# A change to a kernel

A Trainium2 kernel in raw Bass for eight cores. Each change is traced through the code before it is run; then its result is given, and at the end why.

## The inputs

From the reference program:

~~~python
kernel_name = 'mk_macaron_d1_jaxref_r4_af1aa5'
~~~

The reference program's inputs, by name, type and shape, before any split over the cores:

~~~text
L0_attn_x: float32 [16, 1024, 256]
L0_attn_norm_w: float32 [256]
L0_attn_w_in: float32 [256, 1024]
L0_attn_conv_w: float32 [512, 1, 4]
L0_attn_conv_b: float32 [512]
L0_attn_w_x: float32 [512, 48]
L0_attn_w_dt: float32 [16, 512]
L0_attn_b_dt: float32 [512]
L0_attn_A_log: float32 [512, 16]
L0_attn_D: float32 [512]
L0_attn_w_out: float32 [512, 256]
L0_ffn_w_gate: float32 [704, 256]
L0_ffn_w_up: float32 [704, 256]
L0_ffn_w_down: float32 [256, 704]
~~~

## The kernel

This version passes the check below. Parts that the changes do not touch are left out, as marked.

~~~python
import numpy as np
import concourse.bass as bass
from concourse import mybir
from contextlib import ExitStack
F32 = mybir.dt.float32
ALU = mybir.AluOpType
ACT = mybir.ActivationFunctionType
AX = mybir.AxisListType
P = 128
CORES = 8
SEQS, L, D = 2, 1024, 256
UT = 512
NU = SEQS * L // UT
PER_SEQ = L // UT
UK = UT // P
DI, NS, TAPS = 512, 16, 4
RANK = 16
FF = 704
BLK = 16
KD = D // P
ND = DI // P
FK = -(-FF // P)
BANK = 512
# ... lines 24 to 30 stand in the diff
TO_STEP = float(2 ** 22)
LEAST = 1.25 * TO_STEP
SIXTH_UP = float(np.float32((1.0 / 6.0) * (1.0 + 2.0 ** -22)))
UNSCALE = (1.0 / (6.0 * SIXTH_UP)) ** 2
TINY = 1e-12
ROW_B, ROW_C, ROW_DT = 0, NS, 2 * NS
ROWS = 3 * NS
FFN1, MIX, FFN2 = range(3)
# ... lines 39 to 45 stand in the diff
          ("PE", "ACT"): 197, ("PE", "DVE"): 197, ("PE", "PE"): 0, ("PE", "POOL"): 272, ("PE", "SP"): 200,
          ("POOL", "ACT"): 100, ("POOL", "DVE"): 167, ("POOL", "PE"): 200, ("POOL", "POOL"): 102, ("POOL", "SP"): 67,
          ("SP", "ACT"): 100, ("SP", "DVE"): 100, ("SP", "PE"): 100, ("SP", "POOL"): 100, ("SP", "SP"): 50}
CARRY_GROUPS = [range(0, NS // 2), range(NS // 2, NS)]
GROUPS = {(which, u): [range(UK)] for which in (FFN1, MIX, FFN2) for u in range(NU)}
GROUPS[MIX, 0] = [range(k, k + 1) for k in range(UK)]
GROUPS[FFN2, NU - 1] = [range(0, UK // 2), range(UK // 2, UK)]
BY_SCALAR = [(which, u) for which, u in GROUPS if u > 0 and which != FFN2 or u + 1 < NU and which == FFN2]
CHUNK = FF // 2
CHUNKS = FF // CHUNK
GU_PIECES = [(c, up) for c in range(CHUNKS) for up in range(2)]
GU_END = len(GU_PIECES) - 1
DOWN_PIECES = [(0, FK // 2), (FK // 2, FK)]
WEIGHTS = {"gate": [(0, BANK // P), (BANK // P, FK)], "up": [(0, BANK // P), (BANK // P, FK)], "down": [(0, D // P)]}
# ... lines 60 to 65 left out
def schedule():
    steps, last_of, on_port = {}, {}, set()
    def step(engine, ns, name, *args, after=(), follows=(), kind=None, lag=0):
        key = (engine, name, *args)
        if engine == "POOL" and name not in ("load", "add_up") or engine == "DVE" and (name in PORT_STEPS or PORT_PARTS.intersection(args)):
            on_port.add(key)
        kind = (engine, name, kind)
        before = {k: HOP_NS[k[0], engine] for k in after if not any(isinstance(n, int) and n < 0 for n in k)}
        if kind in last_of:
            before.setdefault(last_of[kind], 0)
        for k in follows:
# ... lines 77 to 83 stand in the diff
                          (("up", 1), 1100, 7000), (("down", 0), 550, 10000), ((1,), 550, 12000), ((2,), 550, 13500),
                          ((3,), 550, 15000), (("small",), 17500, 5500)):
        step("SP", ns, "load", *part, lag=lag)
    step("POOL", 1500, "load")
    for n, (w, tiles) in enumerate(WEIGHTS.items()):
        last_of_before = [("DVE", "weight", v, len(WEIGHTS[v]) - 1, "subtract") for v in list(WEIGHTS)[:n][-1:]]
        share = lambda ns, p: 70 + ns * (tiles[p][1] - tiles[p][0]) * (FF if w == "down" else D) // (FK * D)
        before = {p: [("SP", "load", w, p)] for p in range(len(tiles))}
        for part, ns in (("largest", 1600), ("scale", 50), ("inverse", 600), ("divide", 1600)):
# ... lines 93 to 119 left out
    for i, (which, u, k) in enumerate(TILES):
# ... lines 121 to 138 left out
        step("PE", 221, "x_turn", i, after=[("POOL", "x_step", i, "rescale"), ("PE", "gate_up", i - 1, GU_END),
                                            ("DVE", "ffn_out", i - 3)] + [("ACT", "weight", "gate", 1, "place")] * (i == 0))
        step("ACT", 312, "x_turn", i, after=[("PE", "x_turn", i)])
        def h_step(engine, ns, part, *after, chunk=None):
            step(engine, ns, "h_step", i, part, *(() if chunk is None else (chunk,)), kind=part, after=after)
        for piece, (c, up) in enumerate(GU_PIECES):
            last = ("up" if up else "silu", c - 1) if c else ("up" if up else "silu", CHUNKS - 1)
# ... lines 146 to 153 stand in the diff
        h_step("DVE", 350, "inverse", h("scale"))
        h_step("DVE", 800, "divide", h("inverse"), ("PE", "h_turn_rest", i - 2))
        h_step("ACT", 718, "size", h("divide"))
        h_step("DVE", 800, "add", ("ACT", "h_step", i, "size"))
        h_step("DVE", 800, "subtract", h("add"))
        h_step("POOL", 1386, "rescale", h("subtract"))
        step("PE", 434, "h_turn", i, after=[("POOL", "h_step", i, "rescale"), ("ACT", "x_turn", min(i + 2, NTILES - 1)),
# ... lines 161 to 164 left out
        for piece in range(len(DOWN_PIECES)):
# ... lines 166 to 170 left out
    def use(name, *args, parts, readers, bank=MIX_BANK, also=()):
        free_no, free = last_on.get(bank, (0, ("ACT", "weight", "down", 0, "place")))
        uses[(name, *args)] = (len(uses), free_no, bank)
        tensors = [("PE", name, *args, p) for p in range(len(parts))]
        for p, (ns, after) in enumerate(parts):
            step("PE", ns, name, *args, p, after=[*after, free], follows=tensors[:p][-1:] or last_use[:1] * (last_use[0] is not None))
        before = tensors[-1]
        for engine, ns in readers:
            same = engine == readers[-1][0] == last_use[1][0]
            step(engine, ns, name, *args, after=[before, *also], follows=last_use[1:] * same)
            before = (engine, name, *args)
        last_on[bank] = len(uses), before
        last_use[:] = tensors[-1], before
    def mixer_start(u):
# ... lines 185 to 212 left out
        use("turn_c", u, parts=[(150, [("ACT", "project_x", u), ("ACT", "term", NS * (u - 1) - 1, UK - 1)])],
            readers=[("ACT", 160)], bank=next_bank())
        for d in range(ND):
            use("project_dt", u, d, parts=[(856, [("ACT", "project_x", u), ("ACT", "term", NS * (u - 1) - 1, UK - 1)])],
                readers=[("ACT", 1190)], bank=next_bank())
# ... lines 218 to 238 left out
        if u == 0:
            banks[:] = [MIX_BANK, *TURNED]
        for d in range(ND):
            use("skip", u, d, parts=[(940, [])], readers=[("ACT", 527)], bank=next_bank(), also=[("POOL", "add_up", NS * u - NTERM)])
        step("SP", 100, "skip_out", u, after=[("ACT", "skip", u, ND - 1)], lag=4000)
    sp = lambda u, k: ("DVE" if u == 0 or k == 0 else "POOL", "softplus", u, k)
    product = lambda u, half=1: ("DVE", "delta_u", u, half) if u == 0 else ("POOL", "delta_u", u)
# ... lines 246 to 252 stand in the diff
                readers=[("DVE", 600)], bank=bank)
        if u + 1 < NU:
            for d in range(ND):
                gate(d)
                gated(d)
        else:
            for d in range(ND):
                gate(d)
            banks = [*TURNED, *DECAY_BANKS, MIX_BANK]
            for d in range(ND):
                gated(d, banks[d % len(banks)])
        for k2 in range(UK // 2):
# ... lines 265 to 271 stand in the diff
            if n >= NB:
                fetch(m)
            for half in range(2):
                step("POOL", 2350, "feed", m, half, after=[("SP", "b_fetch", m), product(u, half), ("PE", "turn_h", m - NST, UK - 1)] +
                     [("ACT", "carry", m - NST)] * ((m - NST) // NS % PER_SEQ + 1 < PER_SEQ))
                if u % PER_SEQ:
                    step("POOL", 200, "carry_in", m, half, after=[("POOL", "feed", m, half),
                                                                 ("POOL", "first_state", u, [n in g for g in CARRY_GROUPS].index(True))])
            for half in range(2):
# ... lines 281 to 283 left out
                         after=[sp(u, half if u == 0 else 1), ("DVE", "scan", c // ND, c % ND * 2 // ND), ("DVE", "clear_first")])
                step("DVE", 2210, "scan", m, half, after=[("ACT", "decay", m, d), ("POOL", "carry_in" if u % PER_SEQ else "feed", m, half)])
            if u % PER_SEQ + 1 < PER_SEQ:
                step("ACT", 100, "carry", m, after=[("DVE", "scan", m, 1)])
            for k in range(UK):
                t = UK * m + k - len(TURNED)
                step("PE", 470, "turn_h", m, k, after=[("DVE", "scan", m, 1), ("ACT", "term", t // UK, t % UK)] + [("ACT", "skip", 0, ND - 1)] * (t < 0))
# ... lines 291 to 297 stand in the diff
        if u + 1 < NU:
            mixer_start(u + 1)
        mixer_end(u)
    nexts, needs = {k: [] for k in steps}, {k: [] for k in steps}
    for key, (_, _, before) in steps.items():
        for k, hop in before.items():
# ... lines 304 to 314 stand in the diff
        ready = lambda c: max(c[0], port_free) if c[2] in on_port else c[0]
        while len(starts) < len(steps):
            now, _, e = min((max(free[e], min(map(ready, w))), max(free[e], min(w)[0]), e) for e, w in waiting.items() if w)
            chosen = min((c for c in waiting[e] if ready(c) <= now + PATIENCE_NS), key=lambda c: c[1:])
# ... lines 319 to 325 stand in the diff
            for k, delay in nexts[key]:
                at[k] = max(at[k], free[e] + delay)
# ... lines 328 to 342 stand in the diff
    for name, *args in order:
        if name in parts:
            parts[name](*args)
def macaron_kernel(nc, x, norm_w, w_in, conv_w, conv_b, w_x, w_dt, b_dt, a_log, d_skip, w_out,
                   w_gate, w_up, w_down, out):
    with ExitStack() as ctx:
        sb = lambda name, shape, dt=F32: ctx.enter_context(nc.sbuf_tensor(name, shape, dt))
        tokens = sb("tokens", [P, NU * UK, D])
        xnT = sb("xnT", [P, 2, KD, UT])
        delta = sb("delta", [P, 2, ND, UT])
        du = sb("du", [P, 2, ND, UT])
        terms = sb("terms", [P, NTERM, UK, DI])
        csb = sb("csb", [P, 2, UK, 2 * NS])
        xl_xn_f = sb("xl_xn_f", [P, ND, UT])
        conv_in = sb("conv_in", [P, ND, TAPS - 1 + UT])
# ... lines 358 to 364 stand in the diff
        b_sb = sb("b_sb", [P, NB, UT])
        carry_sb = sb("carry_sb", [P, ND, NS])
        first_decay = sb("first_decay", [P, ND, NS])
        b_rows = nc.dram_tensor("b_rows", (NU, NS, UT), F32, kind="Internal").ap()
# ... lines 369 to 375 stand in the diff
        hqT = sb("hqT", [P, FK, P])
        XB, HB = D // BLK, FF // BLK
        x_scale, x_inv, x_abs = sb("x_scale", [P, 2, XB]), sb("x_inv", [P, XB]), sb("x_abs", [P, XB])
        h_scale, h_abs = sb("h_scale", [P, 2, HB]), sb("h_abs", [P, HB])
        wgu = sb("wgu", [P, KD, 2 * FF])
        wd = sb("wd", [P, FK, D])
        win = sb("win", [P, KD, 2 * DI])
# ... lines 383 to 402 left out
        gate_bank, up_bank, b3 = bank(0), bank(1), bank(3)
        decay = bank(DECAY_BANKS[0], NDEC).rearrange("p (b t) -> p b t", t=BANK)
        names = """x_in_0 x_in_1 x_in_2 x_in_3 stored loaded gate_in_0 gate_in_1 up_in_0 up_in_1 down_in_0 rows_cleared ident_done
# ... lines 406 to 409 left out
            term_done skipped added_0 added_1 y_in tanh_z_done
            x_normed xq_step x_scaled x_size x_rounded xq_done xqT_ps xqT_sb gate_done gu_done tanh_g_done silu_done h_done h_step
            h_scaled h_size h_rounded hq_done hqT_ps hqT_sb down_ps ffn_done""".split()
        S = {n: ctx.enter_context(nc.semaphore(n)) for n in names}
        V, A, G, T = nc.vector, nc.scalar, nc.gpsimd, nc.tensor
        flat = lambda ap: ap.rearrange("p a b -> p (a b)")
        unit = lambda u: tokens[:, u * UK:(u + 1) * UK, :]
# ... lines 417 to 423 stand in the diff
        rest = FF - n_full * P
        FG, FD = FK * D, D // P * FF
        raws = {"gate": flat(delta[:, 0])[:, 0:FG], "up": flat(du[:, 0])[:, 0:FG], "down": terms.rearrange("p n k d -> p (n k d)")[:, 0:FD]}
        w_tile = lambda name, i: raws[name][:, i * D:(i + 1) * D]
        mag_w = flat(state[:, 0])[:, 0:FG]
        WB = FG // BLK
        abs_w, scale_w, inv_w = ({name: flat(state[:, 1])[:, (3 * n + k) * WB:(3 * n + k + 1) * WB] for k, name in enumerate(raws)}
                                 for n in range(3))
        GU_W = {"gate": (0, 0, 0.5 * UNSCALE), "up": (4, FF, UNSCALE)}
        DOWN_AT = 4
        def grid_ops(src, dst, mag, absmax, scale, inv, n):
            return dict(
# ... lines 436 to 439 left out
                add=lambda: V.scalar_tensor_tensor(dst, mag, LEAST, dst, ALU.max, ALU.add),
                subtract=lambda: V.scalar_tensor_tensor(dst, mag, LEAST, dst, ALU.max, ALU.subtract),
            )
        order, uses = schedule()
# ... lines 444 to 454 left out
        def norm_no(which, u, k):
            before = [w for w in GROUPS if norm_of(w[0]) == norm_of(which) and w < (which, u)]
            return sum(len(GROUPS[w]) for w in before) + [k in group for group in GROUPS[which, u]].index(True)
        def stats_no(which, u, group):
            before = [w for w in GROUPS if norm_of(w[0]) == norm_of(which) and w not in BY_SCALAR and w < (which, u)]
# ... lines 460 to 466 left out
        freed = lambda *use: (S["bank_free"], uses[use][0] + 1)
        mix_bank = lambda *use: bank(uses[use][2])
        SP_RESTS = 3
        delta_no = lambda u, half=1: half + 1 if u == 0 else u + 2
# ... lines 471 to 486 left out
        with nc.Block() as block:
            @block.sync
            def _(sp):
                def load(what, piece=None):
                    def feed_forward(name, w):
                        first, end = WEIGHTS[name][piece]
                        full = min(end, n_full)
                        sp.dma_start(raws[name][:, first * D:full * D].rearrange("p (i k) -> p i k", k=D),
                                     w[first * P:full * P, :].rearrange("(i p) k -> p i k", p=P))\
                            .then_inc(S[f"{name}_in_{piece}"], 16)
                        if end > n_full:
                            sp.dma_start(w_tile(name, n_full)[0:rest, :], w[n_full * P:FF, :])\
                                .then_inc(S[f"{name}_in_{piece}"], 16)
                    def tokens_in(u):
                        b, at = u // PER_SEQ, u % PER_SEQ * UT
# ... lines 502 to 524 left out
                def b_out(u):
                    sp.wait_ge(*freed("project_x", u))
                    sp.dma_start(b_rows[u], xd[ROW_B:ROW_B + NS, :]).then_inc(S["b_out"], 16)
                def b_fetch(m):
                    if m % NS == 0:
                        sp.wait_ge(S["b_out"], 16 * (m // NS + 1))
                    if m >= NB:
                        sp.wait_ge(S["drive_done"], 2 * (m - NB + 1))
                    sp.dma_start(b_sb[:, m % NB, :], b_rows[m // NS, m % NS].partition_broadcast(P))\
                        .then_inc(b_in(m)[0], 16)
                def ffn_out(i):
                    which, u, k = TILES[i]
                    if which == FFN2:
                        sp.wait_ge(S["ffn_done"], i + 1)
                        b, at = u // PER_SEQ, u % PER_SEQ * UT + k * P
                        sp.dma_start(out[b, at:at + P, :], unit(u)[:, k, :]).then_inc(S["stored"], 16)
                def skip_out(u):
                    sp.wait_ge(*freed("skip", u, ND - 1))
                    sp.dma_start(y_rows[u, 0], flat(terms[:, TERMS * u % NTERM])).then_inc(S["skipped"], 16)
                def y_in(u):
                    sp.wait_ge(S["delta_done"], delta_no(min(u + 1, NU - 1)))
# ... lines 546 to 549 left out
                sp.wait_ge(S["stored"], 16 * NU * UK)
            @block.gpsimd
            def _(g):
# ... lines 553 to 562 left out
                def weight(name, p, part):
                    if part == "rescale":
                        g.wait_ge(S["weights_q"], piece_steps[name, p, "subtract"])
# ... lines 566 to 568 left out
                def stats(which, u, group):
                    k = GROUPS[which, u][group]
                    no, of, k = norm_no(which, u, k[0]), norm_of(which), slice(k[0], k[-1] + 1)
                    mean, variance = mv[:, which, u, k, 0], mv[:, which, u, k, 1]
                    if (which, u) in BY_SCALAR:
                        g.wait_ge(S["stat_sums"], sums_no[which, u, group, 1])
                        G.tensor_scalar(variance, variance, 1.0 / D, LN_EPS, ALU.mult, ALU.add)\
                            .then_inc(S["rstd_done_" + of], 1)
                    else:
                        g.wait_ge(S["stats_done_" + of], stats_no(which, u, group) + 1)
                        G.tensor_scalar(mean, mean, -1.0, None, ALU.mult)
                        G.tensor_scalar(variance, variance, LN_EPS, None, ALU.add)\
                            .then_inc(S["rstd_done_" + of], 1)
                    g.wait_ge(S["rstd_done_" + of], 3 * no + 1)
                    G.tensor_tensor(rstd[:, which, u, k], variance, m_half[:, k], ALU.pow)\
                        .then_inc(S["rstd_done_" + of], 1)
                    g.wait_ge(S["rstd_done_" + of], 3 * no + 2)
                    G.tensor_tensor(mean, mean, rstd[:, which, u, k], ALU.mult)\
                        .then_inc(S["rstd_done_" + of], 1)
# ... lines 588 to 595 left out
                def keep_resid(u):
                    g.wait_ge(S["xl_done"], UK * (u + 1))
                    G.tensor_tensor(unit(u), unit(u), xl, ALU.add).then_inc(S["resid_done"], 1)
                def softplus(u, k):
                    if k == 1 and u:
                        g.wait_ge(S["sp_step"], 2 * u)
                        G.tensor_tensor(ln_sb[:, :, :], e_sb, ln_sb[:, :, :], ALU.subtract).then_inc(S["sp_rest"], 1)
# ... lines 603 to 605 left out
                def delta_u(u, half=None):
                    if u == 0:
                        return
                    g.wait_ge(S["delta_done"], delta_no(u))
                    g.wait_ge(S["u_done"], ND * (u + 1))
                    G.tensor_tensor(du[:, u % 2], delta[:, u % 2], u_act[:, :, :], ALU.mult).then_inc(S["du_done"], 1)
                def feed(m, half):
                    u, of = m // NS, slice(half * ND // 2, (half + 1) * ND // 2)
                    g.wait_ge(S["du_done"], delta_no(u, half))
                    if half == 0:
                        g.wait_ge(*b_in(m))
                        if m >= NST:
                            g.wait_ge(S["hT_ps"], UK * (m - NST + 1))
                            if seq_goes_on((m - NST) // NS):
                                g.wait_ge(S["carry_done"], carry_no(m - NST))
# ... lines 621 to 626 left out
                def add_up(m):
# ... lines 628 to 632 left out
                    if n == 0:
                        g.dma_start(to, flat(terms[:, term_of(m) % NTERM])).then_inc(done, 16)
                    else:
                        if n == 1:
                            g.wait_ge(S["skipped"], 16 * (u + 1))
                        g.dma_start(to, flat(terms[:, term_of(m) % NTERM]), accum_op=ALU.add).then_inc(done, 16)
                def first_state_of(u, group):
                    ns = slice(CARRY_GROUPS[group][0], CARRY_GROUPS[group][-1] + 1)
                    g.wait_ge(S["first_exp"], u // PER_SEQ + 1)
                    g.wait_ge(S["carry_done"], carry_no(NS * (u - 1) + ns.stop - 1))
                    G.tensor_tensor(first_decay[:, :, ns], first_decay[:, :, ns], carry_sb[:, :, ns], ALU.mult)\
                        .then_inc(S["first_done"], 1)
                def carry_in(m, half):
                    u, n = divmod(m, NS)
                    of = slice(half * ND // 2, (half + 1) * ND // 2)
# ... lines 648 to 650 left out
                    G.tensor_tensor(at_first, at_first, first_decay[:, of, n:n + 1], ALU.add).then_inc(S["drive_done"], 1)
# ... lines 652 to 657 left out
                def h_step(i, part):
                    hq = hq2[:, i % 2, :]
                    if part == "rescale":
                        g.wait_ge(S["h_rounded"], i + 1)
                        G.tensor_tensor(blocks(hq), blocks(hq), spread(h_scale[:, i % 2, :], P, HB), ALU.mult)\
                            .then_inc(S["hq_done"], 1)
# ... lines 664 to 667 left out
            def _(a):
                def weight(name, p, part):
# ... lines 670 to 675 left out
                    elif part == "place":
# ... lines 677 to 685 left out
                        else:
                            at, to, factor = GU_W[name]
# ... lines 688 to 691 left out
                def constants():
                    a.wait_ge(S["loaded"], 16 * n_loads[0])
                    A.activation(a_neg[:, :, :], a_neg[:, :, :], ACT.Exp).then_inc(S["small_a"], 1)
# ... lines 695 to 697 left out
                def stats(which, u, group, part):
# ... lines 699 to 703 left out
                    else:
                        a.wait_ge(*freed("project_out", u, tiles[-1] // 2))
# ... lines 706 to 714 left out
                def layer_norm(u, k):
                    a.wait_ge(S["rstd_done_mix"], 3 * norm_no(MIX, u, k) + 3)
                    if k == 0:
                        if u:
                            a.wait_ge(S["resid_done"], u)
                            if u == 1:
                                a.wait_ge(S["sp_rest"], SP_RESTS)
                            else:
                                a.wait_ge(*freed("project_out", u - 2, UK // 2 - 1))
# ... lines 724 to 733 left out
                def turn_in(u, c):
                    a.wait_ge(*filled("turn_in", u, c))
                    A.activation(xnT[:, u % 2, c, :], mix_bank("turn_in", u, c), ACT.Copy, scale=nw[:, c:c + 1])\
                        .then_inc(S["bank_free"], 1)
                def project_in(u, d):
                    if d == 0:
                        if u:
                            a.wait_ge(S["delta_done"], delta_no(u - 1))
# ... lines 742 to 744 left out
                    A.activation(conv[:, d, :], mix_bank("project_in", u, d), ACT.Identity, bias=cb[:, d:d + 1],
                                 scale=cw[:, d, TAPS - 1:TAPS]).then_inc(S["bank_free"], 1)
                def tanh_u(u, d):
# ... lines 748 to 750 left out
                    A.activation(tanh_u_sb[:, d % 2, :], conv[:, d, :], ACT.Tanh).then_inc(S["tanh_u_done"], 1)
                def project_x(u):
                    a.wait_ge(*filled("project_x", u))
                    if u:
                        a.wait_ge(S["b_out"], 16 * u)
                    if seq_goes_on(u):
                        A.activation(halo[:, u % PER_SEQ + 1], conv_in[:, :, UT:], ACT.Copy)
                    A.activation(xd[0:ROWS, :], mix_bank("project_x", u)[0:ROWS, :], ACT.Copy).then_inc(S["bank_free"], 1)
                def turn_c(u):
                    a.wait_ge(*filled("turn_c", u))
                    A.activation(csb[:, u % 2].rearrange("p t n -> p (t n)"), mix_bank("turn_c", u)[:, 0:UK * 2 * NS], ACT.Copy)\
                        .then_inc(S["bank_free"], 1)
                def project_dt(u, d):
                    a.wait_ge(*filled("project_dt", u, d))
                    A.activation(e_sb[:, d, :], mix_bank("project_dt", u, d), ACT.Abs, bias=bdt[:, d:d + 1])
                    A.activation(delta[:, u % 2, d, :], mix_bank("project_dt", u, d), ACT.Relu, bias=bdt[:, d:d + 1])\
                        .then_inc(S["bank_free"], 1)
                def log(u, part=None):
                    if part in (None, "exp"):
                        a.wait_ge(*freed("project_dt", u, ND - 1))
                        A.activation(e_sb, e_sb, ACT.Exp, scale=-1.0).then_inc(S["e_done"], 1)
                    if part != "exp":
                        of = slice(0, ND) if part is None else slice(part * ND // 2, (part + 1) * ND // 2)
                        a.wait_ge(S["e_done"], u + 1)
                        A.activation(ln_sb[:, of, :], e_sb[:, of, :], ACT.Ln, bias=1.0).then_inc(S["ln_done"], 1)
                def skip(u, d):
                    a.wait_ge(*filled("skip", u, d))
                    if d == 0 and u:
                        a.wait_ge(*landed(TERMS * u - NTERM))
                    A.activation(terms[:, TERMS * u % NTERM, :, d * P:(d + 1) * P],
                                 mix_bank("skip", u, d).rearrange("p (k d) -> p k d", d=P), ACT.Copy).then_inc(S["bank_free"], 1)
                def decay_of(m, d):
                    u, n, c = m // NS, m % NS, ND * m + d
                    if n == 0:
                        a.wait_ge(S["delta_done"], delta_no(u, d * 2 // ND))
                    if c == 0:
                        a.wait_ge(S["cleared"], 1)
                    if c >= NDEC:
                        a.wait_ge(S["scan_done"], (c - NDEC) * 2 // ND + 1)
                    A.activation(decay[:, c % NDEC, 1:], delta[:, u % 2, d, 1:], ACT.Exp, scale=a_neg[:, d, n:n + 1])\
                        .then_inc(S["decay_done"], 1)
                def first_decay_of(u):
                    a.wait_ge(S["first_arg"], u // PER_SEQ + 1)
                    A.activation(first_decay[:, :, :], first_decay[:, :, :], ACT.Exp).then_inc(S["first_exp"], 1)
# ... lines 795 to 799 left out
                def term(m, k):
                    u, n = divmod(m, NS)
                    a.wait_ge(S["hT_ps"], UK * m + k + 1)
                    if k == 0:
                        if n == 0:
                            a.wait_ge(*freed("turn_c", u))
                        if term_of(m) >= NTERM:
                            a.wait_ge(*landed(term_of(m) - NTERM))
                    A.activation(terms[:, term_of(m) % NTERM, k, :], bank(TURNED[k % len(TURNED)]), ACT.Copy,
# ... lines 809 to 820 stand in the diff
                        .then_inc(S["xqT_sb"], 1)
                def x_step(i, part):
                    if part == "norm":
                        which, u, tt = TILES[i]
                        a.wait_ge(S["rstd_done_ffn"], 3 * norm_no(which, u, tt) + 3)
                        if i >= 2:
                            a.wait_ge(S["xqT_ps"], i - 1)
                        normalise(xq2[:, i % 2, :], which, u, tt).then_inc(S["x_normed"], 1)
                    elif part == "size":
                        a.wait_ge(S["x_scaled"], i + 1)
                        A.activation(xm2[:, i % 2, :], xq2[:, i % 2, :], ACT.Abs, scale=TO_STEP)\
                            .then_inc(S["x_size"], 1)
                def h_step(i, part):
                    if part == "size":
                        a.wait_ge(S["h_scaled"], i + 1)
                        A.activation(hm2[:, i % 2, :], hq2[:, i % 2, :], ACT.Abs, scale=TO_STEP)\
# ... lines 837 to 845 stand in the diff
                        .then_inc(S["hqT_sb"], 1)
                def h_turn_rest(i):
                    a.wait_ge(S["hqT_ps"], 2 * i + 2)
                    A.activation(hqT[:, 4, :], b3[:, 0:P], ACT.Copy)
                    A.activation(hqT[0:rest, 5, :], b3[0:rest, P:2 * P], ACT.Copy).then_inc(S["hqT_sb"], 1)
                take(order["ACT"], dict(weight=weight, constants=constants, stats=stats, layer_norm=layer_norm,
                                 square=square, rms_norm=rms_norm, turn_in=turn_in, project_in=project_in, tanh_u=tanh_u, project_x=project_x, turn_c=turn_c,
# ... lines 853 to 857 left out
            def _(t):
# ... lines 859 to 879 left out
                def bank_is_free(*use):
                    if uses[use][1]:
                        t.wait_ge(S["bank_free"], uses[use][1])
                def turn_in(u, c, _):
# ... lines 884 to 891 left out
                def project_in(u, d, _):
                    t.wait_ge(*freed("turn_in", u, KD - 1))
# ... lines 894 to 906 left out
                def turn_c(u, _):
                    t.wait_ge(*freed("project_x", u))
# ... lines 909 to 917 left out
                def skip(u, d, _):
# ... lines 919 to 923 left out
                def turn_h(m, k):
                    before = UK * m + k - len(TURNED)
                    if before >= 0:
                        t.wait_ge(S["term_done"], before + 1)
                    else:
                        t.wait_ge(*freed("skip", 0, ND - 1))
# ... lines 930 to 935 left out
                def project_z(u, d, _):
# ... lines 937 to 941 left out
                def turn_y(u, d, _):
# ... lines 943 to 950 left out
                def project_out(u, k2, part):
                    if part == 0:
                        t.wait_ge(*freed("turn_y", u, ND - 1))
# ... lines 954 to 970 left out
                def gate_up(i, k):
# ... lines 972 to 974 left out
                    chunk, up = GU_PIECES[k]
                    if CHUNKS * i + chunk:
                        t.wait_ge(S["h_done" if up else "silu_done"], CHUNKS * i + chunk)
                    at = up * FF + chunk * CHUNK
# ... lines 979 to 991 left out
                def h_turn_rest(i):
# ... lines 993 to 995 left out
                    T.transpose(b3[0:rest, P:2 * P], hq[:, 5 * P:FF], ident[:, :]).then_inc(S["hqT_ps"], 1)
# ... lines 997 to 1006 left out
                take(order["PE"], dict(weight=weight, turn_in=turn_in, project_in=project_in, project_x=project_x,
                                 turn_c=turn_c, project_dt=project_dt, skip=skip, turn_h=turn_h,
                                 project_z=project_z, turn_y=turn_y, project_out=project_out, x_turn=x_turn,
                                 gate_up=gate_up, h_turn=h_turn, h_turn_rest=h_turn_rest, down=down))
            @block.vector
            def _(v):
# ... lines 1013 to 1042 left out
                def stats(which, u, group):
                    tiles = GROUPS[which, u][group]
                    no, of = stats_no(which, u, group), norm_of(which)
# ... lines 1046 to 1049 left out
                    else:
                        v.wait_ge(*freed("project_out", u, tiles[-1] // 2))
                    if no:
                        v.wait_ge(S["stats_done_" + of], no)
# ... lines 1054 to 1060 left out
                    last.then_inc(S["stats_done_" + of], 1)
                def tap(u, d, j):
                    if j == 1:
                        v.wait_ge(*freed("project_in", u, d))
# ... lines 1065 to 1072 left out
                def act_u(u, d):
                    v.wait_ge(S["tanh_u_done"], ND * u + d + 1)
                    if d == 0 and u:
                        v.wait_ge(S["du_done"], delta_no(u - 1))
                        v.wait_ge(*freed("skip", u - 1, ND - 1))
                    V.scalar_tensor_tensor(u_act[:, d, :], tanh_u_sb[:, d % 2, :], 1.0, conv[:, d, :],
                                           ALU.add, ALU.mult).then_inc(S["u_done"], 1)
                def softplus(u, part):
# ... lines 1081 to 1087 left out
                    elif part == "kept":
                        v.wait_ge(S["resid_done"], 1)
                        v.wait_ge(S["e_done"], 1)
                        V.tensor_scalar(lost, e_sb, 1.0, -1.0, ALU.add, ALU.add).then_inc(S["sp_rest"], 1)
                    elif part == "lost":
                        v.wait_ge(S["sp_rest"], 1)
                        V.tensor_tensor(lost, e_sb, lost, ALU.subtract).then_inc(S["sp_rest"], 1)
                    elif part == "rest":
                        v.wait_ge(S["sp_rest"], 2)
                        V.tensor_tensor(delta[:, 0], delta[:, 0], lost, ALU.add).then_inc(S["sp_rest"], 1)
                    elif u == 0:
                        of = slice(part * ND // 2, (part + 1) * ND // 2)
                        v.wait_ge(S["ln_done"], part + 1)
                        v.wait_ge(S["sp_rest"], SP_RESTS)
                        V.tensor_tensor(delta[:, 0, of], delta[:, 0, of], ln_sb[:, of, :], ALU.add).then_inc(S["delta_done"], 1)
                def delta_u(u, half=None):
                    if u == 0:
                        of = slice(half * ND // 2, (half + 1) * ND // 2)
                        v.wait_ge(S["delta_done"], half + 1)
                        v.wait_ge(S["u_done"], ND)
                        V.tensor_tensor(du[:, 0, of], delta[:, 0, of], u_act[:, of, :], ALU.mult).then_inc(S["du_done"], 1)
                def scan(m, half):
                    of = slice(half * ND // 2, (half + 1) * ND // 2)
                    at = (ND * m + half * ND // 2) % NDEC
                    v.wait_ge(S["decay_done"], ND * m + of.stop)
# ... lines 1113 to 1115 left out
                        .then_inc(S["scan_done"], 1)
                def clear_first():
                    v.wait_ge(*freed("project_dt", 0, ND - 1))
                    V.memset(decay[:, :, 0:1], 0.0).then_inc(S["cleared"], 1)
                def first_decay_of(u):
                    v.wait_ge(S["delta_done"], delta_no(u))
                    V.tensor_tensor(first_decay[:, :, :], a_neg[:, :, :],
# ... lines 1123 to 1136 stand in the diff
                    pair = flat(unit(u)[:, 2 * k2:2 * k2 + 2, :])
                    V.tensor_tensor(pair, pair, mix_bank("project_out", u, k2), ALU.add).then_inc(S["bank_free"], 1)
                def x_step(i, part):
                    xq, xm = xq2[:, i % 2, :], xm2[:, i % 2, :]
                    ops = grid_ops(xq, xq, xm, x_abs[:, :], x_scale[:, i % 2, :], x_inv[:, :], XB)
                    if part not in ops:
                        return
# ... lines 1144 to 1158 left out
                    elif part == "subtract":
                        ins.then_inc(S["x_rounded"], 1)
                    else:
                        chain("xq_step", ins)
                def h_step(i, part, chunk=None):
                    hq, hm = hq2[:, i % 2, :], hm2[:, i % 2, :]
                    ops = grid_ops(hm, hq, hm, h_abs[:, :], h_scale[:, i % 2, :], h_abs[:, :], HB)
# ... lines 1166 to 1174 stand in the diff
                        v.wait_ge(S["gu_done"], CHUNKS * i + chunk + 1)
                        V.tensor_tensor(hm[:, of], hm[:, of], up_bank[:, 0:CHUNK], ALU.mult).then_inc(S["h_done"], 1)
                    elif part in ops:
                        if part == "largest":
                            v.wait_ge(S["h_done"], CHUNKS * (i + 1))
                            if i:
                                v.wait_ge(S["h_step"], counts["h_step"])
                                v.wait_ge(S["h_scaled"], i)
                        elif part == "add":
                            v.wait_ge(S["h_size"], i + 1)
                        else:
                            v.wait_ge(S["h_step"], counts["h_step"])
                        if part == "scale" and i >= 2:
                            v.wait_ge(S["hq_done"], i - 1)
                        if part == "divide" and i >= 2:
                            v.wait_ge(S["hqT_ps"], 2 * i - 2)
                        ins = ops[part]()
                        if part == "divide":
                            ins.then_inc(S["h_scaled"], 1)
                        elif part == "subtract":
                            ins.then_inc(S["h_rounded"], 1)
                        else:
                            chain("h_step", ins)
                def ffn_out(i):
                    which, u, k = TILES[i]
                    v.wait_ge(S["down_ps"], i + 1)
                    V.scalar_tensor_tensor(unit(u)[:, k, :], b3[:, D:2 * D], 0.5, unit(u)[:, k, :],
                                           ALU.mult, ALU.add).then_inc(S["ffn_done"], 1)
                take(order["DVE"], dict(weight=weight, constants=constants, stats=stats, tap=tap, act_u=act_u,
                                 softplus=softplus, delta_u=delta_u, scan=scan, clear_first=clear_first,
                                 first_decay=first_decay_of,
                                 project_z=project_z, turn_y=turn_y, project_out=project_out, x_step=x_step,
                                 h_step=h_step, ffn_out=ffn_out))
# ... lines 1208 to 1210 left out
def kernel(**inputs):
# ... lines 1212 to 1215 left out
    for name in _INS:
# ... lines 1217 to 1219 left out
        args.append(nc.dram_tensor(f"in_{name}", shape, mybir.dt.from_np(a.dtype), kind="ExternalInput").ap())
    args.append(nc.dram_tensor("out_0", (SEQS, L, D), F32, kind="ExternalOutput").ap())
# ... lines 1222 to 1226 left out
~~~

## The check

Each version is built for the chip and then run in the instruction-level simulator with its race detector on. The run must end, and the outputs must be finite and agree with the reference within bounds. A version can fail by a data race, a semaphore race, a deadlock, NaN or inf, wrong values, a read of memory that it has not written, or a refusal by the build. The simulator fills memory that was never written with NaN and refuses most reads of bytes that still belong to an earlier tile.

## Change 1, to the kernel above

~~~diff
--- before.py
+++ after.py
@@ -24,7 +24,7 @@
 LN_EPS = 1e-5
 RMS_EPS = 2.0 ** -23
 MIX_BANK, TURNED, DECAY_BANKS = 5, (2, 4), (6, 7)
-NDEC, NST, NB, NTERM = len(DECAY_BANKS), 3, 3, 2
+NDEC, NST, NB, NTERM = len(DECAY_BANKS), 3, 3, 3
 TERMS, SUMS = NS + 1, 2
 sum_of, sum_no = lambda m: (m + 1) % SUMS, lambda m: m // SUMS + 1
 term_of = lambda m: m // NS * TERMS + 1 + m % NS
@@ -39,7 +39,19 @@
 TILES = [(FFN1, u, k) for u in range(NU) for k in range(UK)] + [(FFN2, u, k) for u in range(NU) for k in range(UK)]
 NTILES = len(TILES)
 ENGINES = ("SP", "POOL", "ACT", "PE", "DVE")
-PE_PACE = 1.2
+CLOCK_WINDOW_NS, CLOCK_SHARE, PE_PACE_BACK = 3413, 0.41, 1.15
+class Clock:
+    def __init__(self):
+        self.full, self.work, self.window = False, 0.0, 0
+    def run(self, at, work):
+        while work > 0:
+            while at >= (self.window + 1) * CLOCK_WINDOW_NS:
+                self.full, self.work = self.work >= CLOCK_SHARE * CLOCK_WINDOW_NS, 0.0
+                self.window += 1
+            pace = 1 if self.full else 2
+            took = min(work * pace, (self.window + 1) * CLOCK_WINDOW_NS - at)
+            at, work, self.work = at + took, work - took / pace, self.work + took / pace
+        return at
 PATIENCE_NS, ROUNDS = 40, 18
 HOP_NS = {("ACT", "ACT"): 50, ("ACT", "DVE"): 142, ("ACT", "PE"): 270, ("ACT", "POOL"): 218, ("ACT", "SP"): 145,
           ("DVE", "ACT"): 128, ("DVE", "DVE"): 127, ("DVE", "PE"): 200, ("DVE", "POOL"): 155, ("DVE", "SP"): 120,
@@ -77,7 +89,7 @@
             before.setdefault(k, 0)
         assert all(k in steps or k[1] in LATER for k in before), (key, before)
         last_of[kind] = key
-        steps[key] = (ns * PE_PACE if engine == "PE" else ns, lag, before)
+        steps[key] = (ns, lag, before)
     LATER = {"ffn_out", "h_turn", "x_turn", "h_step", "x_step", "project_out", "accumulate", "softplus", "keep_resid",
              "turn_y", "feed", "term", "add_up", "skip_out", "y_in", "gate_up", "skip", "delta_u", "h_turn_rest", "down", "scan", "project_x"}
     for part, ns, lag in ((("gate", 0), 550, 4200), (("gate", 1), 1100, 3600), ((0,), 550, 5500), (("up", 0), 550, 7000),
@@ -146,8 +158,8 @@
             step("PE", 1185, "gate_up", i, piece, after=[("ACT", "x_turn", i), ("DVE", "h_step", i if c else i - 1, *last)] +
                  [("ACT", "weight", "up", 1, "place")] * (i == 0))
             if up:
-                step("ACT", 393, "tanh_g", i, c, after=[("PE", "gate_up", i, piece - 1), ("DVE", "h_step", i - 1, "silu", c)])
-                h_step("DVE", 435, "silu", ("ACT", "tanh_g", i, c), h("subtract", i - 2), chunk=c)
+                step("ACT", 393, "tanh_g", i, c, after=[("PE", "gate_up", i, piece - 1), h("subtract", i - 2)])
+                h_step("DVE", 435, "silu", ("ACT", "tanh_g", i, c), chunk=c)
                 h_step("DVE", 435, "up", ("DVE", "h_step", i, "silu", c), ("PE", "gate_up", i, piece), chunk=c)
         h_step("DVE", 800, "largest", ("DVE", "h_step", i, "up", CHUNKS - 1), h("divide", i - 1))
         h_step("DVE", 100, "scale", h("largest"), ("POOL", "h_step", i - 2, "rescale"))
@@ -246,7 +258,9 @@
     def mixer_end(u):
         step("SP", 100, "y_in", u, after=[("POOL", "add_up", NS * (u + 1) - 1)] + [sp(u + 1, 1)] * (u + 1 < NU), lag=9000)
         def gate(d):
-            use("project_z", u, d, parts=[(1712, [product(u)] * (u + 1 == NU))], readers=[("ACT", 500), ("DVE", 600)])
+            use("project_z", u, d, parts=[(1712, [])], readers=[("ACT", 500), ("DVE", 600)],
+                also=[("POOL", "keep_resid", min(u + 1, NU - 1)), ("ACT", "turn_in", min(u + 1, NU - 1), KD - 1)] +
+                     [("DVE", "project_out", u - 1, UK // 2 - 1)] * (u + 1 == NU))
         def gated(d, bank=MIX_BANK):
             use("turn_y", u, d, parts=[(880, [("SP", "y_in", u),
                                               ("POOL", "keep_resid", min(u + 1, NU - 1))])],
@@ -265,7 +279,7 @@
             use("project_out", u, k2, parts=[(1700, [("DVE", "turn_y", u, ND - 1)])] * 2, readers=[("DVE", 600)],
                 bank=MIX_BANK if u + 1 < NU else (DECAY_BANKS[0], MIX_BANK)[k2 % 2])
     def fetch(m):
-        step("SP", 100, "b_fetch", m, after=[("POOL", "feed", m - NB, 1)] + [("SP", "b_out", m // NS)], lag=5000)
+        step("SP", 100, "b_fetch", m, after=[("POOL", "feed", m - NB, 1)] + [("SP", "b_out", m // NS)], lag=6500)
     def mixer_scan(u):
         for m in range(NS * u, NS * (u + 1)):
             n = m % NS
@@ -291,7 +305,7 @@
                 step("ACT", 613, "term", m, k, after=[("PE", "turn_h", m, k), ("ACT", "skip", u, ND - 1)] +
                      ([("POOL", "add_up", m - NTERM)] if n >= NTERM else [("SP", "skip_out", u)] * n))
             step("POOL", 900, "add_up", m, after=[("ACT", "term", m, UK - 1), ("POOL", "add_up", m - SUMS)] +
-                 [("SP", "skip_out", u)] * (n == 1), lag=9500)
+                 [("SP", "skip_out", u)] * (n == 1), lag=11500)
     mixer_start(0)
     for u in range(NU):
         mixer_scan(u)
@@ -304,11 +318,11 @@
             delay = hop and hop + steps[k][1]
             nexts[k].append((key, delay))
             needs[key].append((k, delay))
-    def plan(nexts, needs, rank):
+    def plan(nexts, needs, rank, clock=None):
         missing = {k: len(needs[k]) for k in steps}
         at, free = dict.fromkeys(steps, 0), dict.fromkeys(ENGINES, 0)
         waiting, starts, order = {e: [] for e in ENGINES}, {}, {e: [] for e in ENGINES}
-        port_free = 0
+        port_free, took = 0, {}
         for k in steps:
             if not missing[k]:
                 waiting[k[0]].append((0, -rank[k], k))
@@ -319,7 +333,9 @@
             waiting[e].remove(chosen)
             key = chosen[2]
             starts[key] = max(now, ready(chosen))
-            free[e] = starts[key] + steps[key][0]
+            ns = steps[key][0]
+            took[key] = (clock.run(starts[key], ns) - starts[key] if clock else ns * PE_PACE_BACK) if e == "PE" else ns
+            free[e] = starts[key] + took[key]
             if key in on_port:
                 port_free = free[e]
             order[e].append(key[1:])
@@ -328,15 +344,11 @@
                 missing[k] -= 1
                 if not missing[k]:
                     waiting[k[0]].append((at[k], -rank[k], k))
-        return starts, order, max(free.values())
-    def ends(starts):
-        return {k: starts[k] + steps[k][0] for k in steps}
+        return {k: starts[k] + took[k] for k in steps}, order, max(free.values())
     plans, rank = [], dict.fromkeys(steps, 0)
     for _ in range(ROUNDS):
-        starts, _, _ = plan(needs, nexts, rank)
-        rank = ends(starts)
-        starts, order, end = plan(nexts, needs, rank)
-        rank = ends(starts)
+        rank, _, _ = plan(needs, nexts, rank)
+        rank, order, end = plan(nexts, needs, rank, Clock())
         plans.append((end, len(plans), order))
     return min(plans)[2], uses
 def take(order, parts):
@@ -358,7 +370,6 @@
         conv = sb("conv", [P, ND, UT])
         u_act = sb("u_act", [P, ND, UT])
         tanh_u_sb = sb("tanh_u_sb", [P, 2, UT])
-        z_sb = sb("z_sb", [P, 2, UT])
         xd = sb("xd", [P, UT])
         halo = sb("halo", [P, 2, ND, TAPS - 1])
         state = sb("state", [P, NST, ND, UT])
@@ -369,7 +380,6 @@
         y_rows = nc.dram_tensor("y_rows", (NU, SUMS, P, UK * DI), F32, kind="Internal").ap()
         xq2 = sb("xq2", [P, 2, D])
         xm2 = sb("xm2", [P, 2, D])
-        th = sb("th", [P, FF])
         hq2 = sb("hq2", [P, 2, FF])
         hm2 = sb("hm2", [P, 2, FF])
         xqT = sb("xqT", [P, KD, P])
@@ -417,7 +427,6 @@
         xl = flat(xl_xn_f[:, 0:2, :]).rearrange("p (k d) -> p k d", d=D)
         xn = flat(xl_xn_f[:, 2:4, :]).rearrange("p (k d) -> p k d", d=D)
         fused = xl_xn_f
-        z_of = lambda u, d: z_sb[:, d % 2, :] if u + 1 < NU else u_act[:, d, :]
         e_sb, ln_sb = conv_in[:, :, 0:UT], conv
         y_back = [conv_in[:, :, 0:UT], conv[:, :, :]]
         n_full = FF // P
@@ -809,12 +818,13 @@
                                  scale=csb[:, u % 2, k, NS + n:NS + n + 1]).then_inc(S["term_done"], 1)
                 def project_z(u, d):
                     a.wait_ge(*filled("project_z", u, d))
-                    if u + 1 == NU:
-                        a.wait_ge(S["du_done"], delta_no(u))
-                        a.wait_ge(*freed("skip", u, ND - 1))
+                    if d == 0:
+                        a.wait_ge(S["resid_done"], min(u + 2, NU))
+                        if u + 1 == NU:
+                            a.wait_ge(*freed("project_out", u - 1, UK // 2 - 1))
                     elif d >= 2:
                         a.wait_ge(*freed("turn_y", u, d - 2))
-                    A.activation(z_of(u, d), mix_bank("project_z", u, d), ACT.Tanh).then_inc(S["tanh_z_done"], 1)
+                    A.activation(fused[:, d, :], mix_bank("project_z", u, d), ACT.Tanh).then_inc(S["tanh_z_done"], 1)
                 def x_turn(i):
                     a.wait_ge(S["xqT_ps"], i + 1)
                     A.activation(xqT[:, :, :].rearrange("p c t -> p (c t)"), b3[:, 0:KD * P], ACT.Copy)\
@@ -837,9 +847,9 @@
                             .then_inc(S["h_size"], 1)
                 def tanh_g(i, c):
                     a.wait_ge(S["gate_done"], CHUNKS * i + c + 1)
-                    if i:
-                        a.wait_ge(S["silu_done"], CHUNKS * (i - 1) + c + 1)
-                    A.activation(th[:, c * CHUNK:(c + 1) * CHUNK], gate_bank[:, 0:CHUNK], ACT.Tanh).then_inc(S["tanh_g_done"], 1)
+                    if i >= 2:
+                        a.wait_ge(S["h_rounded"], i - 1)
+                    A.activation(hm2[:, i % 2, c * CHUNK:(c + 1) * CHUNK], gate_bank[:, 0:CHUNK], ACT.Tanh).then_inc(S["tanh_g_done"], 1)
                 def h_turn(i):
                     a.wait_ge(S["hqT_ps"], 2 * i + 1)
                     A.activation(hqT[:, 0:4, :].rearrange("p c t -> p (c t)"), b3, ACT.Copy)\
@@ -1123,14 +1133,12 @@
                                     delta[:, u % 2, :, 0:1].to_broadcast([P, ND, NS]), ALU.mult).then_inc(S["first_arg"], 1)
                 def project_z(u, d):
                     v.wait_ge(S["tanh_z_done"], ND * u + d + 1)
-                    V.scalar_tensor_tensor(z_of(u, d), z_of(u, d), 1.0, mix_bank("project_z", u, d), ALU.add, ALU.mult)\
+                    V.scalar_tensor_tensor(fused[:, d, :], fused[:, d, :], 1.0, mix_bank("project_z", u, d), ALU.add, ALU.mult)\
                         .then_inc(S["bank_free"], 1)
                 def turn_y(u, d):
-                    if d == 0:
-                        v.wait_ge(S["resid_done"], min(u + 2, NU))
                     v.wait_ge(*freed("project_z", u, d))
                     v.wait_ge(*filled("turn_y", u, d))
-                    V.tensor_tensor(fused[:, d, :], z_of(u, d), mix_bank("turn_y", u, d), ALU.mult).then_inc(S["bank_free"], 1)
+                    V.tensor_tensor(fused[:, d, :], fused[:, d, :], mix_bank("turn_y", u, d), ALU.mult).then_inc(S["bank_free"], 1)
                 def project_out(u, k2):
                     v.wait_ge(S["resid_done"], u + 1)
                     v.wait_ge(*filled("project_out", u, k2))
@@ -1166,9 +1174,7 @@
                     of = None if chunk is None else slice(chunk * CHUNK, (chunk + 1) * CHUNK)
                     if part == "silu":
                         v.wait_ge(S["tanh_g_done"], CHUNKS * i + chunk + 1)
-                        if i >= 2:
-                            v.wait_ge(S["h_rounded"], i - 1)
-                        V.scalar_tensor_tensor(hm[:, of], th[:, of], 1.0, gate_bank[:, 0:CHUNK], ALU.add, ALU.mult)\
+                        V.scalar_tensor_tensor(hm[:, of], hm[:, of], 1.0, gate_bank[:, 0:CHUNK], ALU.add, ALU.mult)\
                             .then_inc(S["silu_done"], 1)
                     elif part == "up":
                         v.wait_ge(S["silu_done"], CHUNKS * i + chunk + 1)
~~~

### Trace

1. The diff, hunk by hunk.
 - NTERM goes 2 to 3: `terms` has three slots, and the `% NTERM` and `landed(... - NTERM)` distances change.
 - `PE_PACE` gives way to a `Clock` model. The `plan` and `steps` hunks use it, so only the issue order changes.
 - The `tanh_g` and `silu` planner edges move the subtract(i-2) edge to ACT.
 - The `project_z` planner step drops the product edge and gains keep_resid, turn_in and project_out edges on its readers.
 - The lags for b_fetch and add_up grow.
 - `z_sb`, `th` and `z_of` are removed.
 - ACT `project_z` writes `fused[:, d, :]` under new waits. ACT `tanh_g` writes `hm2`.
 - DVE `project_z`, `turn_y` and `silu` work in place on `fused` and `hm`.

2. Space. `terms` grows by 4*512*4 = 8192 B per partition. `z_sb` frees 4096 B and `th` frees 2816 B, so the net growth is 1280 B. The total cannot be formed, because several allocations are left out.

3. Do three term slots keep each writer behind its DMA?
 - With TERMS = 17, skip(u) uses slot 17u % 3 and waits `landed(17u - 3)`, the term with n=13 of unit u-1. The planner edge `add_up NS*u - 3` names that same m.
 - Term n=0 waits on 17u-2 (n=14), n=1 on 17u-1 (n=15), n=2 on 17u (the skip) and n=3 on 17u+1 (n=0).
 - At u=0, terms 1 and 2 have no predecessor and take no wait. m=2 is term 3 and waits for term 0, in the same slot. At m=63, term_of = 51+1+15 = 67, and it waits for 64.
 - The slots close, given that `landed` maps as its name says; its body is left out.

4. With NTERM = 2, the wait for term m-2 also kept add_up(m) behind add_up(m-2) on the same sum row. Is that lost? The planner keeps `("POOL", "add_up", m - SUMS)`, but the kernel wait would sit in left-out lines at the head of `add_up`. Nothing printed shows it missing, so this stays an unresolved risk and not a finding.

5. `tanh_g` in `hm2`.
 - For i=0 and i=1 the halves are fresh. For i=2 ACT waits `h_rounded >= 1`, meaning tile 0's subtract, the last reader of `hm2[0]`, has completed.
 - At i=31 it waits for 30, which is tile 29's subtract, of the same parity.
 - The tile's own order is tanh_g, silu after `tanh_g_done`, up after `silu_done`, largest after `h_done`. Each printed wait covers the in-place read.
 - The removed `silu_done` wait guarded `th`, which is gone. The gate bank is still held by PE's wait on `silu_done` before it reuses the bank.
 - This closes.

6. May ACT write `fused` at d=0?
 - Its first half is `xl`, read by POOL keep_resid and by ACT. Its second half is `xn`, read by PE turn_in.
 - For u=0 ACT waits `resid_done >= 2`, so keep_resid(1) is complete. The planner edge on ACT turn_in(1, 1) puts that instruction earlier in ACT's queue, and it waited `filled`, so PE has read `xn`.
 - The older PE project_out(u-1) reads are behind layer_norm(u+1)'s wait on `freed("project_out", u - 1, 1)`. For u=3 there is no next unit, and the new wait on `freed("project_out", 2, 1)` takes its place.
 - The removed `du_done` and skip waits protected `u_act`, which project_z no longer writes.

7. What does the branch on d do now? Before, u=3 took the first arm for every d, so `elif d >= 2` never ran in the last unit. Now the first arm is `if d == 0:`, and `elif d >= 2: a.wait_ge(*freed("turn_y", u, d - 2))` runs for u=3 at d=2 and d=3.

8. For u=0..2 the planner calls `gate(d)` then `gated(d)`, so the uses are numbered z0, y0, z1, y1, z2, y2, z3, y3. At z2 ACT waits for y0's count, which is below z2's, and y0 needs only z0. That is satisfiable.

9. For u=3 the planner runs `for d in range(ND): gate(d)` and only then the `gated` loop. Let project_z(3,0) have number b.
 - z0..z3 are b, b+1, b+2, b+3, and turn_y(3,0) is b+4.
 - `freed` returns `uses[use][0] + 1`, so ACT's project_z(3,2) waits for `bank_free >= b+5`.
 - Each use adds one. Before z2 the semaphore can hold the uses numbered below b, plus z0 and z1, which is b+2.

10. Can anything else lift it to b+5?
 - z2's increment is on DVE's `project_z`, which waits `tanh_z_done >= 4*3 + 2 + 1 = 15`. Only ACT's project_z(3,2) supplies the fifteenth, and it is the one blocked.
 - z3 shares MIX_BANK with z2, so PE waits through `bank_is_free` for z2's count before filling it. The planner chains each use's tensor step behind the previous one (`follows=... last_use[:1]`), so PE turn_y(3,0) stands behind project_z(3,3) in PE's queue.
 - project_out(3, ...) comes later still. No increment is left.

11. Could a different plan reorder this away? Numbers are given by the order of `use` calls, not by the chosen plan, so the target b+5 is fixed. ACT's project_z steps also follow in kind order. Every plan holds the cycle: ACT z2 waits for turn_y 0, behind PE z3, behind DVE z2, behind ACT z2.

12. The planner does not see it. Its edges for project_z contain no turn_y, so `schedule()` finishes with an order and the cycle exists only in the emitted waits. The planner keys added in `also` all name steps that exist for u=0..3. For u=0 the project_out edge is multiplied by False.

13. DVE `turn_y` lost its `resid_done` wait. It now waits `freed("project_z", u, d)`, whose ACT stage at d=0 already waited for that value. Output on `fused` and inputs from SBUF `fused` and one PSUM bank are legal for VectorE.

14. Ranking. The hang in step 9 is certain on every schedule, in the last unit's gating. The add_up order in step 4 and the space total in step 2 rest on unseen lines, and nothing printed shows either failing. The forecast is a deadlock: ACT stops at project_z(3,2), waiting for turn_y(3,0).

Verdict before the run: it deadlocks (chance of passing: 3 in 100).

### Result

The version deadlocked.

~~~text
DeadlockException: Deadlock detected!
simulate(): machine quiescent with 34 timeline(s) still parked — deadlock:
  core 0 I-1309: parked on SemWait { wait: SyncWait { sync_type: semaphore, id: 156, ant_name: Some("hT_ps"), wait_mode: sem_ge_imm, wait_value: Some(240), wait_reg: None }, receive_overhead_ns: 35 }
  core 0 I-247: parked on SemWait { wait: SyncWait { sync_type: semaphore, id: 184, ant_name: Some("ffn_done"), wait_mode: sem_ge_imm, wait_value: Some(23), wait_reg: None }, receive_overhead_ns: 0 }
  core 0 I-3530: parked on SemWait { wait: SyncWait { sync_type: semaphore, id: 132, ant_name: Some("bank_free"), wait_mode: sem_ge_imm, wait_value: Some(99), wait_reg: None }, receive_overhead_ns: 8 }
  core 0 I-6629: parked on SemWait { wait: SyncWait { sync_type: semaphore, id: 132, ant_name: Some("bank_free"), wait_mode: sem_ge_imm, wait_value: Some(97), wait_reg: None }, receive_overhead_ns: 29 }
[cut]
~~~

## Trying a fix

Step 9 found it. `bank_free` 99 is ACT's `freed("turn_y", 3, 0)` in `project_z(3, 2)`, with b = 94; 97 is PE's bank wait before `project_z(3, 3)`. The wait guarded the two `z_sb` slots, but `fused` has one per `d`. The repair drops it.

~~~diff
--- before.py
+++ after.py
@@ -823,6 +823,4 @@
                         if u + 1 == NU:
                             a.wait_ge(*freed("project_out", u - 1, UK // 2 - 1))
-                    elif d >= 2:
-                        a.wait_ge(*freed("turn_y", u, d - 2))
                     A.activation(fused[:, d, :], mix_bank("project_z", u, d), ACT.Tanh).then_inc(S["tanh_z_done"], 1)
                 def x_turn(i):
~~~

Each `project_z` of a unit writes its own `fused[:, d, :]`, and the `d == 0` waits already cover that tensor's older readers. In units 0 to 2 the shared `MIX_BANK` orders each gate behind the previous `turn_y` anyway. No semaphore total or allocation changes. What remains is the rest of unit 3, which the hang hid, and the accumulate order in the left-out head of `add_up`; its planner edge suggests a matching wait. Chance of passing: 88 in 100.

The patched version passed the check.

The run confirms that the deleted wait held up the last unit, and that no further fault shows in the simulator; the patched version was not run on a chip. The patch cures the fault and gives up nothing. b = 94 includes left-out `use` calls. "The `d == 0` waits already cover that tensor's older readers" is false in units 0 to 2. In units 1 and 2 the reads of `project_out(u - 1)` are covered by the wait of `layer_norm(u + 1)`, and unit 0 has no older ones. In units 0 to 2 PE's `turn_in(u + 1)` reads of `xn` are covered because ACT's own `turn_in(u + 1, KD - 1)`, which waits for them, stands earlier in ACT's queue.

## Why change 1 failed

An increment that can come only after the blocked instruction itself cannot release that instruction's wait. The rule comes from the emitted waits and the queue order, and no issue order breaks the cycle. Before the change the same `elif` followed `if u + 1 == NU:`, so the last unit never reached it. The same waits would hang a chip.

The trace in hindsight. Steps 7, 9 and 10 decided it, with the real cause.
Step 8: "y0 needs only z0" is false. PE's turn_y(u,0) also has `("SP", "y_in", u)` and keep_resid in front of it; neither depends on z2, so the conclusion stands.
Step 12: "Its edges for project_z contain no turn_y" holds only for the last unit. In units 0 to 2 `use` adds the previous reader of MIX_BANK as `free`, so PE's project_z(u, d) has DVE's turn_y(u, d - 1) in front of it for d >= 1. In unit 3 the z uses follow each other on that bank, so the planner has no such edge and the conclusion stands there.
The doubts in step 2 (space) and step 4 (add_up order) are settled for the simulator: the patched version keeps NTERM = 3 and showed neither fault. Step 3 rested on the left-out body of `landed`, step 4 on left-out lines of `add_up`.

To carry over. When a buffer ring is replaced or an `if`/`elif` guard is rewritten, list for each unit which arm now runs, and test every newly reached cumulative wait against the order in which the uses are numbered and queued.
